# A change to a kernel

A Trainium2 kernel in raw Bass. Each change is traced through the code before it is run; then its result is given, and at the end why.

## The kernel

This version passes the check below. Lines that stand in the diff are not repeated here, as marked.

~~~python
import concourse.bass as bass
from concourse import mybir
from contextlib import ExitStack
P = 128
D_HALVES = 2
# ... lines 6 to 16 stand in the diff
    first, side = 0, fields // 2
    while side:
        yield first, side
        first += fields // 2 * side
        side //= 2
def rows_of_w1(fields, features):
    order, rows = field_order(fields), []
    for _, side in squares(fields):
        for b in range(fields // 2 // side):
            for a in range(2 * b * side, (2 * b + 1) * side):
                for c in range((2 * b + 1) * side, (2 * b + 2) * side):
                    i, j = sorted((order[a], order[c]))
                    rows.append(i * (fields - 1) - i * (i - 1) // 2 + j - i - 1)
    return rows + list(range(len(rows), features))
def build(nc, dense_ctx, ids, ids_by_field, table_row_numbers, tables, w1, b1, w2, b2, w3, y):
    f32, i32, u32, f32r = mybir.dt.float32, mybir.dt.int32, mybir.dt.uint32, mybir.dt.float32r
    ALU, ACT = mybir.AluOpType, mybir.ActivationFunctionType
    batch, fields = ids.shape
    width = tables[0].shape[1]
    ctx_width = dense_ctx.shape[1]
    h1, h2 = w1.shape[1], w2.shape[1]
    pairs_of_fields = fields * (fields - 1) // 2
    features = pairs_of_fields + ctx_width
    tiles = batch // P
    groups = P // QUAD
    firsts = fields - 1
    bank_groups = 8
    fills = groups // bank_groups
# ... lines 45 to 75 stand in the diff
        def psum(name, shape):
            return ctx.enter_context(nc.psum_tensor(name, shape, f32))
# ... lines 78 to 104 stand in the diff
        gram_out = [gram_ps[k][:, 0:bank_groups * TILED * firsts].rearrange("p (g n) -> p g n", g=bank_groups)
                    for k in range(2)]
# ... lines 107 to 120 stand in the diff
        ident_filled = sem("ident_filled")
        ident_ready = sem("ident_ready")
        transposed = [sem(f"transposed{h}") for h in range(D_HALVES)]
        emb_copied = [sem(f"emb_copied{h}") for h in range(D_HALVES)]
        gram_done = [sem(f"gram_done{k}") for k in range(2)]
        dots_copied = [sem(f"dots_copied{k}") for k in range(2)]
        dots_spread = sem("dots_spread")
        packed_ready = [sem(f"packed_ready{k}") for k in range(2)]
        turned = [sem(f"turned{k}") for k in range(2)]
        feat_copied = [sem(f"feat_copied{k}") for k in range(2)]
        layer1_done = [sem(f"layer1_done{k}") for k in range(2)]
        hid1_copied = [sem(f"hid1_copied{k}") for k in range(2)]
        layer2_done = [sem(f"layer2_done{k}") for k in range(2)]
        hid2_copied = [sem(f"hid2_copied{k}") for k in range(2)]
        layer3_done = sem("layer3_done")
        y_copied = sem("y_copied")
        y_stored = sem("y_stored")
        def wait(eng, s, value):
            if value > 0:
                eng.wait_ge(s, value)
        block = ctx.enter_context(nc.Block())
        @block.sync
# ... lines 143 to 222 stand in the diff
                    wait(pe, y_copied, t)
                else:
                    wait(pe, hid2_copied[1], t)
                for g in range(bank_groups):
                    s = (fill * bank_groups + g) * QUAD
                    for h in range(D_HALVES):
                        for c in range(0, QUAD, TILED):
                            own = emb_t[u][:, h, s + c:s + c + TILED, :]
                            last = nc.tensor.matmul(gram_out[k][c * fields:(c + TILED) * fields, g, :],
                                                    own.rearrange("p s f -> p (s f)"), own[:, :, 0:firsts],
                                                    start=(h == 0), stop=(h == D_HALVES - 1))
                last.then_inc(gram_done[k], 1)
            def turn(t):
# ... lines 236 to 242 stand in the diff
                                               ident[:])
                    if j == k1 // 2 - 1:
                        last.then_inc(turned[k], 1)
            def layer1(t):
                for k in range(2):
                    pe.wait_ge(feat_copied[k], t + 1)
                for m in range(m1):
                    k, at = m * 2 // m1, (m % (m1 // 2)) * P
                    for i in range(k1):
                        last = nc.tensor.matmul(mlp_ps[k][:, at:at + P], w1_sb[:, i, m * P:(m + 1) * P],
                                                feat_t[:, i, :], start=(i == 0), stop=(i == k1 - 1))
                    if m % (m1 // 2) == m1 // 2 - 1:
                        last.then_inc(layer1_done[k], 1)
            def layer2(t):
                for k in range(2):
                    pe.wait_ge(hid1_copied[k], t + 1)
                for m in range(m2):
                    for i in range(m1):
                        last = nc.tensor.matmul(mlp_ps[m][:, 0:P], w2_sb[:, i, m * P:(m + 1) * P],
                                                hid1_t[:, i, :], start=(i == 0), stop=(i == m1 - 1))
                    last.then_inc(layer2_done[m], 1)
            def layer3(t):
# ... lines 265 to 323 stand in the diff
            fill = 2 * turn_of_bank + k
            eng.wait_ge(gram_done[k], t * fills_each + turn_of_bank + 1)
            for s in range(QUAD):
                own, at = slice(s * fields, (s + 1) * fields), s % TILED * firsts
                last = copy(dots[own, :, fill * bank_groups:(fill + 1) * bank_groups].rearrange("p f g -> p g f"),
# ... lines 329 to 334 stand in the diff
                    seen = dots_t[:].rearrange("p (b x) -> p b x", b=count)[:, :, 0:side * fields]
                    seen = seen.rearrange("p b (i j) -> p b i j", j=fields)[:, :, :, side:2 * side]
                    to = packed[:, first:first + count * side * side]
                    last = copy(to.rearrange("p (b i j) -> p b i j", b=count, j=side), seen)
            last.then_inc(packed_ready[who], 1)
        def turn_copy(eng, k, copy, t):
            eng.wait_ge(turned[k], t + 1)
            half = slice(k * k1 // 2, (k + 1) * k1 // 2)
            copy(feat_t[:, half, :], mlp_ps[k][:, 0:k1 // 2 * P].rearrange("p (k s) -> p k s", s=P)
                 ).then_inc(feat_copied[k], 1)
        def layer1_copy(eng, k, bias_relu, t):
            eng.wait_ge(layer1_done[k], t + 1)
            for j in range(m1 // 2):
                m = k * m1 // 2 + j
                last = bias_relu(hid1_t[:, m, :], mlp_ps[k][:, j * P:(j + 1) * P], b1_sb[:, m:m + 1])
# ... lines 350 to 355 stand in the diff
            copy = nc.vector.tensor_copy
            def bias_relu(out, x, bias):
                return nc.vector.tensor_scalar(out, x, bias, 0.0, ALU.add, ALU.max)
            def split_table(n):
                dve.wait_ge(tables_high, n + 1)
# ... lines 361 to 418 stand in the diff
            def bias_relu(out, x, bias):
                return nc.scalar.activation(out, x, ACT.Relu, bias=bias)
            def high_table(n):
# ... lines 422 to 460 stand in the diff
    from concourse.bass_utils import run_bass_kernel_spmd
    nc = bacc.Bacc("TRN2", target_bir_lowering=False, num_devices=1)
    arrays, aps = {}, {}
    for name, a in list(inputs.items()):
        a = np.ascontiguousarray(a)
        inputs[name] = a
    inputs["ids_by_field"] = np.ascontiguousarray(inputs["ids"].T)
    rows = inputs[f"tbl_{SELECTED[0]}"].shape[0] // SELECT_CHUNKS
    numbers = np.arange(rows * SELECT_CHUNKS, dtype=np.float32)
    inputs["table_row_numbers"] = numbers.reshape(rows, SELECT_CHUNKS)
    inputs["W_top1"] = inputs["W_top1"][rows_of_w1(inputs["ids"].shape[1], inputs["W_top1"].shape[0])]
    for name, a in inputs.items():
        arrays[f"in_{name}"] = a
        aps[name] = nc.dram_tensor(f"in_{name}", a.shape, mybir.dt.from_np(a.dtype), kind="ExternalInput").ap()
    batch, fields = inputs["ids"].shape
    y = nc.dram_tensor("out_y", (batch, 1), mybir.dt.float32, kind="ExternalOutput").ap()
    build(nc, aps["dense_ctx"], aps["ids"], aps["ids_by_field"], aps["table_row_numbers"],
          [aps[f"tbl_{f}"] for f in range(fields)],
          aps["W_top1"], aps["b_top1"], aps["W_top2"], aps["b_top2"], aps["W_top3"], y)
    r = run_bass_kernel_spmd(nc, [arrays], core_ids=[0])
    return r.results[0]["out_y"]
~~~

## The check

Each version is built for the chip and then run in the instruction-level simulator with its race detector on. The run must end, and the outputs must be finite and agree with the reference within bounds. A version can fail by a data race, a semaphore race, a deadlock, NaN or inf, wrong values, a read of memory that it has not written, or a refusal by the build. The simulator fills memory that was never written with NaN and refuses most reads of bytes that still belong to an earlier tile. The race detector takes semaphore waits and drains, with what follows from them, as order. Queue order serves between TensorE's matmuls and transposes, except in the row-tile case below; on another engine it does not order a compute instruction's write after an earlier compute instruction's read, whatever the distance. It also counts as data races, when nothing orders them, two engines on one PSUM bank and 32-partition quadrant, reads included; two matmuls from different row tiles of one tiling mode into one bank and quadrant; and two Pool instructions in which different Q7 cores both read or both write the same 16 partitions, the cores being counted from each operand's start partition. A wait on an engine's compute instruction covers its earlier compute instructions. Most reads of SBUF or PSUM bytes last written under another tensor's name are refused, padding included.

## Change 1, to the kernel above

~~~diff
--- before.py
+++ after.py
@@ -6,11 +6,13 @@
 QUAD = 4
 PAIR = 2
 DMA = 16
-SELECTED = (22, 24, 27, 31)
+SELECTED = (19, 20, 22, 24, 27, 31)
 SELECT_CHUNKS = 8
-RING = 8
+RING = 13
+SPRAY = 16
 TILED = 2
-SPRAY = 16
+EARLY = 2
+AHEAD = 4
 def field_order(fields):
     return [f for f in range(fields) if f not in SELECTED] + list(SELECTED)
 def squares(fields):
@@ -45,31 +47,43 @@
     fills_each = fills // 2
     k1, m1, m2 = features // P, h1 // P, h2 // P
     assert width == D_HALVES * P and features == k1 * P and fields == groups == P // QUAD
-    assert k1 == 4 and m1 == 4 and m2 == 2 and tiles % PAIR == 0 and fills_each == 2 and fills == QUAD
+    assert k1 == 4 and m1 == 4 and m2 == 2 and tiles % PAIR == 0 and fills == 4
     order = field_order(fields)
     n_sel = len(SELECTED)
+    n_rows = fields - n_sel
     pair_cols = PAIR * P
     select_rows = tables[SELECTED[0]].shape[0] // SELECT_CHUNKS
+    part = SELECT_CHUNKS // 2
     sprayed_rows = select_rows // SPRAY * SPRAY
     assert all(tables[f].shape[0] == SELECT_CHUNKS * select_rows for f in SELECTED) and select_rows <= P
-    def places(t, k):
-        end = fields if t < PAIR else fields - n_sel
-        return range(k * QUAD, min((k + 1) * QUAD, end))
-    def quads(t):
-        return fields // QUAD if t < PAIR else -(-(fields - n_sel) // QUAD)
-    quads_before = [sum(quads(i) for i in range(t)) for t in range(tiles + 1)]
-    every_quad = [(t, k) for t in range(tiles) for k in range(quads(t))]
+    quads = -(-n_rows // QUAD)
+    def places(k):
+        return range(k * QUAD, min((k + 1) * QUAD, n_rows))
+    quad_sems = RING // QUAD + 1
+    every_quad = [(t, k) for t in range(tiles) for k in range(quads)]
+    def slots(g):
+        t, k = every_quad[g]
+        return [(t * n_rows + place) % RING for place in places(k)]
+    def quad_of_row(j):
+        t, place = divmod(j, n_rows)
+        return t * quads + place // QUAD
     def rows_landed(g):
-        return sum(len(places(*every_quad[i])) for i in range(g % RING, g + 1, RING))
-    early = n_sel // 2
+        return sum(len(places(every_quad[i][1])) for i in range(g % quad_sems, g + 1, quad_sems))
     def jobs(t):
-        p, at = (t + 1) // PAIR, range(0, early) if t % PAIR else range(early, n_sel)
-        return [(p, i) for i in at] if 1 <= p < tiles // PAIR else []
+        p, at = (t + 1) // PAIR, range(0, EARLY) if t % PAIR else range(EARLY, n_sel)
+        if t == 0:
+            at = range(0, n_sel)
+        return [(p, i) for i in at] if p < tiles // PAIR else []
     def job_number(p, i):
-        return (p - 1) * n_sel + i
-    n_jobs = (tiles // PAIR - 1) * n_sel
+        return p * n_sel + i
     def jobs_in_bank(bank, p):
-        return len(range(bank, p * n_sel, 2))
+        return len(range(bank, (p + 1) * n_sel, 2))
+    turns_at_start = quads + AHEAD
+    turns_odd, turns_even = 6, 8
+    def quad_turned(t, at):
+        pairs_before, odd = divmod(t - 1, PAIR)
+        g = turns_at_start + pairs_before * (turns_odd + turns_even) + odd * turns_odd + at
+        return g if g < len(every_quad) else None
     with ExitStack() as ctx:
         def sbuf(name, shape, dt=f32):
             return ctx.enter_context(nc.sbuf_tensor(name, shape, dt))
@@ -78,27 +92,29 @@
         def sem(name):
             return ctx.enter_context(nc.semaphore(name))
         ids_sb = sbuf("ids_sb", [P, tiles, fields], i32)
-        rows = [sbuf(f"rows{r}", [P, QUAD, width]) for r in range(RING)]
+        rows = sbuf("rows", [P, RING, width])
         emb_t = [sbuf(f"emb_t{u}", [P, D_HALVES, P, fields]) for u in range(PAIR)]
-        dots = sbuf("dots", [P, firsts, groups])
+        dots_sb = sbuf("dots", [P, firsts * groups])
+        dots = dots_sb[:].rearrange("p (f g) -> p f g", g=groups)
+        packed = dots_sb[:, 0:features]
         dots_t = sbuf("dots_t", [P, (fields + 1) * fields])
-        packed = sbuf("packed", [P, features])
-        feat_t = sbuf("feat_t", [P, k1, P])
-        hid1_t = sbuf("hid1_t", [P, m1, P])
+        feat_t = dots_t[:, 0:k1 * P].rearrange("p (k s) -> p k s", s=P)
+        hid1_t = dots_t[:, k1 * P:(k1 + m1) * P].rearrange("p (k s) -> p k s", s=P)
         hid2_t = sbuf("hid2_t", [P, m2, P])
-        y_sb = sbuf("y_sb", [P, PAIR])
+        y_sb = hid2_t[0:1, 0, :]
+        ctx_sb = sbuf("ctx_sb", [P, tiles, ctx_width])
         w1_sb = sbuf("w1_sb", [P, k1, h1])
         w2_sb = sbuf("w2_sb", [P, m1, h2])
         w3_sb = sbuf("w3_sb", [P, m2])
         b1_sb = sbuf("b1_sb", [P, m1])
         b2_sb = sbuf("b2_sb", [P, m2])
         ident = sbuf("ident", [P, P])
-        sel_raw = emb_t[1][0:select_rows].rearrange("p h s f -> p (h s f)")[
-            :, 0:n_sel * SELECT_CHUNKS * width].rearrange("p (n x) -> p n x", n=n_sel)
         sel_high = sbuf("sel_high", [select_rows, n_sel, SELECT_CHUNKS, width], f32r)
+        sel_at = -(-nc.sbuf_base // 32) * 32
         sel_low = sbuf("sel_low", [select_rows, n_sel, SELECT_CHUNKS, width], f32r)
+        sel_raw = nc.alloc_sbuf_tensor_at("sel_raw", [select_rows, n_sel, SELECT_CHUNKS * width], f32, offset=sel_at)
         sel_ids = [sbuf(f"sel_ids{s}", [P, pair_cols], i32) for s in range(2)]
-        onehot = [sbuf(f"onehot{s}", [select_rows, SELECT_CHUNKS, pair_cols], f32r) for s in range(2)]
+        onehot = sbuf("onehot", [select_rows, SELECT_CHUNKS, pair_cols], f32r)
         row_numbers = sbuf("row_numbers", [select_rows, SELECT_CHUNKS])
         tr_ps = [[psum(f"tr_ps{h}{b}", [P, QUAD, P]) for b in range(2)] for h in range(D_HALVES)]
         gram_ps = [psum(f"gram_ps{k}", [P, QUAD * P]) for k in range(2)]
@@ -107,14 +123,14 @@
         mlp_ps = gram_ps
         sel_ps = [psum(f"sel_ps{b}", [P, D_HALVES, pair_cols]) for b in range(2)]
         ids_loaded = [sem(f"ids_loaded{i}") for i in range(2)]
-        rows_loaded = [sem(f"rows_loaded{r}") for r in range(RING)]
+        rows_loaded = [sem(f"rows_loaded{r}") for r in range(quad_sems)]
         tables_loaded = [sem(f"tables_loaded{n}") for n in range(n_sel)]
         numbers_loaded = sem("numbers_loaded")
         tables_high = sem("tables_high")
         tables_split = sem("tables_split")
         sel_ids_loaded = [sem(f"sel_ids_loaded{s}") for s in range(2)]
-        onehot_built = sem("onehot_built")
-        selected = sem("selected")
+        onehot_built = [sem(f"onehot_built{s}") for s in range(2)]
+        half_selected = [sem(f"half_selected{s}") for s in range(2)]
         sel_copied = [[sem(f"sel_copied{b}{u}") for u in range(PAIR)] for b in range(2)]
         weights_loaded = sem("weights_loaded")
         ctx_loaded = sem("ctx_loaded")
@@ -143,80 +159,85 @@
         def _(sp):
             def load_sel_ids(p, i):
                 j = job_number(p, i)
-                wait(sp, onehot_built, j - 1)
+                wait(sp, onehot_built[1], j - 1)
                 f = SELECTED[i]
                 sp.dma_start(sel_ids[j % 2][:], ids_by_field[f:f + 1, p * pair_cols:(p + 1) * pair_cols]
                              .to_broadcast([P, pair_cols])).then_inc(sel_ids_loaded[j % 2], DMA)
-            def load_ctx(t):
-                wait(sp, turned[1], t)
-                sp.dma_start(packed[:, pairs_of_fields:], dense_ctx[t * P:(t + 1) * P, :]).then_inc(ctx_loaded, DMA)
-            def store_y(p):
-                sp.wait_ge(y_copied, (p + 1) * PAIR)
-                with nc.allow_non_contiguous_dma(reason="the results, a word per sample"):
-                    sp.dma_start(y[p * pair_cols:(p + 1) * pair_cols, :].rearrange("(u p) o -> p (u o)", p=P),
-                                 y_sb[:]).then_inc(y_stored, DMA)
+            def load_table(n):
+                table = tables[SELECTED[n]].rearrange("(p c) w -> p (c w)", c=SELECT_CHUNKS)
+                sp.dma_start(sel_raw[0:sprayed_rows, n, :], table[0:sprayed_rows, :]).then_inc(tables_loaded[n], DMA)
+                sp.dma_start(sel_raw[sprayed_rows:select_rows, n, :], table[sprayed_rows:select_rows, :]
+                             ).then_inc(tables_loaded[n], DMA)
             sp.dma_start(ids_sb[:, 0, :], ids[0:P, :]).then_inc(ids_loaded[0], DMA)
             sp.dma_start(ids_sb[:, 1:tiles, :], ids[P:batch, :].rearrange("(t p) f -> p t f", p=P)
                          ).then_inc(ids_loaded[1], DMA)
             sp.dma_start(row_numbers[:], table_row_numbers).then_inc(numbers_loaded, DMA)
-            for n, f in enumerate(SELECTED):
-                table = tables[f].rearrange("(p c) w -> p (c w)", c=SELECT_CHUNKS)
-                sp.dma_start(sel_raw[0:sprayed_rows, n, :], table[0:sprayed_rows, :]).then_inc(tables_loaded[n], DMA)
-                sp.dma_start(sel_raw[sprayed_rows:select_rows, n, :], table[sprayed_rows:select_rows, :]
-                             ).then_inc(tables_loaded[n], DMA)
-            for job in jobs(1):
+            for job in jobs(0)[:2]:
                 load_sel_ids(*job)
+            load_table(0)
+            for n in range(1, n_sel):
+                sp.wait_ge(rows_loaded[(n - 1) % quad_sems], rows_landed(n - 1) * DMA)
+                load_table(n)
             sp.dma_start(w1_sb[:], w1.rearrange("(k p) n -> p k n", p=P)).then_inc(weights_loaded, DMA)
             sp.dma_start(w2_sb[:], w2.rearrange("(k p) n -> p k n", p=P)).then_inc(weights_loaded, DMA)
+            sp.dma_start(ctx_sb[:], dense_ctx.rearrange("(t p) n -> p t n", p=P)).then_inc(ctx_loaded, DMA)
+            for job in jobs(0)[2:4]:
+                load_sel_ids(*job)
             with nc.allow_non_contiguous_dma(reason="columns of a few hundred words, once"):
                 sp.dma_start(w3_sb[:], w3.rearrange("(k p) o -> p (k o)", p=P)).then_inc(weights_loaded, DMA)
                 sp.dma_start(b1_sb[:], b1.rearrange("(k p) -> p k", p=P)).then_inc(weights_loaded, DMA)
                 sp.dma_start(b2_sb[:], b2.rearrange("(k p) -> p k", p=P)).then_inc(weights_loaded, DMA)
-            load_ctx(0)
+            for job in jobs(0)[4:]:
+                load_sel_ids(*job)
+            for job in jobs(1):
+                load_sel_ids(*job)
             for t in range(1, tiles + 1):
-                for job in jobs(t + 1):
+                sooner = 2 if t % PAIR else 1
+                for job in jobs(t + 1)[:sooner]:
                     load_sel_ids(*job)
-                if t < tiles:
-                    load_ctx(t)
-                if t % PAIR == 0:
-                    store_y(t // PAIR - 1)
-            sp.wait_ge(y_stored, DMA * (tiles // PAIR))
+                sp.wait_ge(y_copied, t)
+                sp.dma_start(y[(t - 1) * P:t * P, :].rearrange("s o -> o s"), y_sb).then_inc(y_stored, DMA)
+                for job in jobs(t + 1)[sooner:]:
+                    load_sel_ids(*job)
+            sp.wait_ge(y_stored, DMA * tiles)
         @block.gpsimd
         def _(pool):
             nc.gpsimd.memset(ident[:], 1.0).then_inc(ident_filled, 1)
             pool.wait_ge(ident_filled, 1)
             nc.gpsimd.affine_select(out=ident[:], in_=ident[:], compare_op=ALU.is_equal, fill=0.0, base=0,
                                     pattern=[[-1, P]], channel_multiplier=1).then_inc(ident_ready, 1)
+            freed = 0
             for g, (t, k) in enumerate(every_quad):
                 if k == 0 and t < 2:
                     pool.wait_ge(ids_loaded[t], DMA)
-                wait(pool, transposed[1], g - RING + 1)
-                for j, place in enumerate(places(t, k)):
+                for slot, place in zip(slots(g), places(k)):
+                    j = t * n_rows + place - RING
+                    if j >= 0 and quad_of_row(j) >= freed:
+                        freed = quad_of_row(j) + 1
+                        pool.wait_ge(transposed[1], freed)
                     f = order[place]
                     pool.indirect_dma_start(
-                        out=rows[g % RING][:, j, :], out_offset=None, in_=tables[f],
+                        out=rows[:, slot, :], out_offset=None, in_=tables[f],
                         in_offset=bass.IndirectOffsetOnAxis(ap=ids_sb[:, t, f:f + 1].bitcast(u32), axis=0),
-                    ).then_inc(rows_loaded[g % RING], DMA)
+                    ).then_inc(rows_loaded[g % quad_sems], DMA)
         @block.tensor
         def _(pe):
-            def transpose(t, k):
-                if k >= quads(t):
+            def transpose(g, h):
+                if g is None:
                     return
-                g = quads_before[t] + k
-                pe.wait_ge(rows_loaded[g % RING], rows_landed(g) * DMA)
-                for h in range(D_HALVES):
-                    wait(pe, emb_copied[h], g - 1)
-                    for j in range(len(places(t, k))):
-                        last = nc.tensor.transpose(tr_ps[h][g % 2][:, j, :], rows[g % RING][:, j, h * P:(h + 1) * P],
-                                                   ident[:])
-                    last.then_inc(transposed[h], 1)
+                if h == 0:
+                    pe.wait_ge(rows_loaded[g % quad_sems], rows_landed(g) * DMA)
+                wait(pe, emb_copied[h], g - 1)
+                for j, slot in enumerate(slots(g)):
+                    last = nc.tensor.transpose(tr_ps[h][g % 2][:, j, :], rows[:, slot, h * P:(h + 1) * P], ident[:])
+                last.then_inc(transposed[h], 1)
             def gram(t, fill):
                 u, k, turn_of_bank = t % PAIR, fill % 2, fill // 2
                 if fill == 0:
                     for h in range(D_HALVES):
-                        pe.wait_ge(emb_copied[h], quads_before[t + 1])
+                        pe.wait_ge(emb_copied[h], (t + 1) * quads)
                     for b in range(2):
-                        wait(pe, sel_copied[b][u], jobs_in_bank(b, t // PAIR))
+                        pe.wait_ge(sel_copied[b][u], jobs_in_bank(b, t // PAIR))
                 if turn_of_bank:
                     pe.wait_ge(dots_copied[k], t * fills_each + turn_of_bank)
                 elif k == 0:
@@ -236,7 +257,6 @@
                 for k in range(2):
                     pe.wait_ge(dots_copied[k], (t + 1) * fills_each)
                     pe.wait_ge(packed_ready[k], t + 1)
-                pe.wait_ge(ctx_loaded, (t + 1) * DMA)
                 for i in range(k1):
                     k, j = i * 2 // k1, i % (k1 // 2)
                     last = nc.tensor.transpose(mlp_ps[k][:, j * P:(j + 1) * P], packed[:, i * P:(i + 1) * P],
@@ -265,59 +285,108 @@
                 for k in range(2):
                     pe.wait_ge(hid2_copied[k], t + 1)
                 for i in range(m2):
-                    last = nc.tensor.matmul(mlp_ps[0][:, 0:1], hid2_t[:, i, :], w3_sb[:, i:i + 1],
+                    last = nc.tensor.matmul(mlp_ps[0][0:1, 0:P], w3_sb[:, i:i + 1], hid2_t[:, i, :],
                                             start=(i == 0), stop=(i == m2 - 1))
                 last.then_inc(layer3_done, 1)
-            def select(p, i):
+            def select(job, h):
+                if job is None:
+                    return
+                p, i = job
                 j = job_number(p, i)
-                if j == 0:
-                    pe.wait_ge(tables_split, n_sel)
-                pe.wait_ge(onehot_built, j + 1)
-                for u in range(PAIR):
-                    wait(pe, sel_copied[j % 2][u], j // 2)
-                for h in range(D_HALVES):
-                    for c in range(SELECT_CHUNKS):
+                if h == 0:
+                    if p == 0:
+                        pe.wait_ge(tables_split, i + 1)
+                    for u in range(PAIR):
+                        wait(pe, sel_copied[j % 2][u], j // 2)
+                for half in range(2):
+                    if h == 0:
+                        pe.wait_ge(onehot_built[half], j + 1)
+                    for c in range(half * part, (half + 1) * part):
                         for table in (sel_high, sel_low):
                             last = nc.tensor.matmul(sel_ps[j % 2][:, h, :], table[:, i, c, h * P:(h + 1) * P],
-                                                    onehot[j % 2][:, c, :], start=(c == 0 and table is sel_high),
+                                                    onehot[:, c, :], start=(c == 0 and table is sel_high),
                                                     stop=(c == SELECT_CHUNKS - 1 and table is sel_low))
-                last.then_inc(selected, 1)
-            def period(t):
-                turning = (lambda k: transpose(t, k)) if t < tiles else (lambda k: None)
-                now = jobs(t)
-                for fill in range(fills):
-                    turning(fill)
-                    gram(t - 1, fill)
-                turning(4)
-                for job in now[:1]:
-                    select(*job)
+                    if h == 1:
+                        last.then_inc(half_selected[half], 1)
+            def odd_period(t):
+                early = (jobs(t) + [None] * EARLY)[:EARLY]
+                def turning(at):
+                    for h in range(D_HALVES):
+                        transpose(quad_turned(t, at), h)
+                gram(t - 1, 0)
+                select(early[0], 0)
+                turning(0)
+                gram(t - 1, 1)
+                select(early[0], 1)
+                turning(1)
+                gram(t - 1, 2)
+                gram(t - 1, 3)
+                turning(2)
+                for h in range(D_HALVES):
+                    select(early[1], h)
                 turn(t - 1)
-                turning(5)
+                turning(3)
                 if t == 1:
                     pe.wait_ge(weights_loaded, 5 * DMA)
                 layer1(t - 1)
+                turning(4)
+                layer2(t - 1)
+                transpose(quad_turned(t, 5), 0)
+                layer3(t - 1)
+                transpose(quad_turned(t, 5), 1)
+            def even_period(t):
+                late = (jobs(t) + [None] * 4)[:4]
+                def turning(at):
+                    for h in range(D_HALVES):
+                        transpose(quad_turned(t, at), h)
+                gram(t - 1, 0)
+                gram(t - 1, 1)
+                turning(0)
+                gram(t - 1, 2)
+                gram(t - 1, 3)
+                turning(1)
+                for h in range(D_HALVES):
+                    select(late[0], h)
+                turn(t - 1)
+                turning(2)
+                layer1(t - 1)
+                turning(3)
+                layer2(t - 1)
+                select(late[1], 0)
+                layer3(t - 1)
+                select(late[1], 1)
+                turning(4)
+                for h in range(D_HALVES):
+                    select(late[2], h)
+                turning(5)
+                select(late[3], 0)
                 turning(6)
-                layer2(t - 1)
+                select(late[3], 1)
                 turning(7)
-                for job in now[1:]:
-                    select(*job)
-                layer3(t - 1)
             pe.wait_ge(ident_ready, 1)
-            for k in range(quads(0)):
-                transpose(0, k)
-            for t in range(1, tiles + 1):
-                period(t)
-        def emb_copy(eng, h, copy, t, k):
-            if t >= tiles or k >= quads(t):
+            first_jobs = jobs(0)
+            for g in range(turns_at_start):
+                for h in range(D_HALVES):
+                    transpose(g, h)
+                for job in first_jobs[g - 2:g - 1] if g >= 2 else []:
+                    for h in range(D_HALVES):
+                        select(job, h)
+            for t in range(1, tiles + 1, PAIR):
+                odd_period(t)
+                even_period(t + 1)
+        def emb_copy(eng, h, copy, g):
+            if g is None:
                 return
-            g, at = quads_before[t] + k, places(t, k)
+            (t, k) = every_quad[g]
+            at = places(k)
             eng.wait_ge(transposed[h], g + 1)
             copy(emb_t[t % PAIR][:, h, :, at[0]:at[-1] + 1].rearrange("p (g s) f -> p f s g", s=QUAD),
                  tr_ps[h][g % 2][:, 0:len(at), :].rearrange("p f (s g) -> p f s g", s=QUAD)
                  ).then_inc(emb_copied[h], 1)
-        def sel_copy(copy, p, i, u):
+        def sel_copy(copy, job, u):
+            p, i = job
             j = job_number(p, i)
-            copy(emb_t[u][:, :, :, fields - n_sel + i].rearrange("p h (g s) -> p h s g", s=QUAD),
+            copy(emb_t[u][:, :, :, n_rows + i].rearrange("p h (g s) -> p h s g", s=QUAD),
                  sel_ps[j % 2][:, :, u * P:(u + 1) * P].rearrange("p h (s g) -> p h s g", s=QUAD)
                  ).then_inc(sel_copied[j % 2][u], 1)
         def dots_copy(eng, k, copy, t, turn_of_bank):
@@ -329,6 +398,8 @@
                             gram_out[k][own, :, at:at + firsts])
             last.then_inc(dots_copied[k], 1)
         def pack_copy(who, copy, t):
+            if who == 0:
+                copy(packed[:, pairs_of_fields:], ctx_sb[:, t, :])
             for first, side in squares(fields):
                 if (side == fields // 2) == (who == 1):
                     count = fields // 2 // side
@@ -350,6 +421,8 @@
             last.then_inc(hid1_copied[k], 1)
         def layer2_copy(eng, k, bias_relu, t):
             eng.wait_ge(layer2_done[k], t + 1)
+            if k == 0:
+                wait(eng, y_stored, t * DMA)
             bias_relu(hid2_t[:, k, :], mlp_ps[k][:, 0:P], b2_sb[:, k:k + 1]).then_inc(hid2_copied[k], 1)
         @block.vector
         def _(dve):
@@ -361,58 +434,102 @@
                 nc.vector.tensor_tensor(sel_low[:, n].rearrange("p c w -> p (c w)"), sel_raw[:, n, :],
                                         sel_high[:, n].rearrange("p c w -> p (c w)").bitcast(f32), ALU.subtract
                                         ).then_inc(tables_split, 1)
-            def build_onehot(p, i, half):
-                j = job_number(p, i)
+            def build_onehot(job, half):
+                if job is None:
+                    return
+                j = job_number(*job)
                 if half == 0:
                     if j == 0:
                         dve.wait_ge(numbers_loaded, DMA)
                     dve.wait_ge(sel_ids_loaded[j % 2], (j // 2 + 1) * DMA)
-                    wait(dve, selected, j - 1)
-                part = SELECT_CHUNKS // 2
-                for c in range(half * part, (half + 1) * part):
-                    last = nc.vector.tensor_scalar(onehot[j % 2][:, c, :], sel_ids[j % 2][0:select_rows, :],
-                                                   row_numbers[:, c:c + 1], None, ALU.is_equal)
-                if half == 1:
-                    last.then_inc(onehot_built, 1)
+                wait(dve, half_selected[half], j)
+                for c in range(part):
+                    at = half * part + c
+                    last = nc.vector.tensor_scalar(onehot[:, at, :], sel_ids[j % 2][0:select_rows, :],
+                                                   row_numbers[:, at:at + 1], None, ALU.is_equal)
+                last.then_inc(onehot_built[half], 1)
             def spread(t):
                 for k in range(2):
                     dve.wait_ge(dots_copied[k], (t + 1) * fills_each)
-                nc.vector.transpose(dots_t[:, 0:firsts * fields], dots[:].rearrange("p f g -> p (f g)")
-                                    ).then_inc(dots_spread, 1)
-            def period(t):
-                halves = [(job, half) for job in jobs(t) for half in range(2)]
-                for k in range(fills):
-                    emb_copy(dve, 0, copy, t, k)
-                    if k % 2 == 0:
-                        dots_copy(dve, 0, copy, t - 1, k // 2)
-                    for job, half in halves[k:k + 1]:
-                        build_onehot(*job, half)
-                if t % PAIR == 0:
-                    for p, i in jobs(t - 1):
-                        dve.wait_ge(gram_done[1], t * fills_each)
-                        sel_copy(copy, p, i, 1)
-                emb_copy(dve, 0, copy, t, 4)
-                spread(t - 1)
-                dve.wait_ge(dots_spread, t)
-                pack_copy(0, copy, t - 1)
+                nc.vector.transpose(dots_t[:, 0:firsts * fields], dots_sb[:]).then_inc(dots_spread, 1)
+            def y_copy(t):
+                dve.wait_ge(layer3_done, t + 1)
+                copy(y_sb, mlp_ps[0][0:1, 0:P]).then_inc(y_copied, 1)
+            def turn_dots(t):
+                spread(t)
+                dve.wait_ge(dots_spread, t + 1)
+                pack_copy(0, copy, t)
+            def odd_period(t):
+                early = (jobs(t) + [None] * EARLY)[:EARLY]
+                next_late = (jobs(t + 1) + [None])[0]
+                def emb(at):
+                    emb_copy(dve, 0, copy, quad_turned(t, at))
+                dots_copy(dve, 0, copy, t - 1, 0)
+                emb(0)
+                build_onehot(early[1], 0)
+                build_onehot(early[1], 1)
+                emb(1)
+                dots_copy(dve, 0, copy, t - 1, 1)
+                emb(2)
+                turn_dots(t - 1)
                 turn_copy(dve, 0, copy, t - 1)
-                emb_copy(dve, 0, copy, t, 5)
+                emb(3)
                 layer1_copy(dve, 0, bias_relu, t - 1)
-                emb_copy(dve, 0, copy, t, 6)
+                build_onehot(next_late, 0)
+                emb(4)
                 layer2_copy(dve, 0, bias_relu, t - 1)
-                emb_copy(dve, 0, copy, t, 7)
-                dve.wait_ge(layer3_done, t)
-                if t % PAIR == 1:
-                    wait(dve, y_stored, (t - 1) // PAIR * DMA)
-                copy(y_sb[:, (t - 1) % PAIR:(t - 1) % PAIR + 1], mlp_ps[0][:, 0:1]).then_inc(y_copied, 1)
-            for k in range(quads(0)):
-                emb_copy(dve, 0, copy, 0, k)
-                if k >= 4 and k - 4 < n_sel:
-                    split_table(k - 4)
-            for t in range(1, tiles + 1):
-                if t == 1:
-                    dve.wait_ge(weights_loaded, 5 * DMA)
-                period(t)
+                build_onehot(next_late, 1)
+                emb(5)
+                y_copy(t - 1)
+            def even_period(t):
+                late = (jobs(t) + [None] * 4)[:4]
+                next_early = (jobs(t + 1) + [None])[0]
+                def emb(at):
+                    emb_copy(dve, 0, copy, quad_turned(t, at))
+                after = [late[i + 1] if late[i + 1:] and late[i + 1] else next_early if late[i] else None
+                         for i in range(4)]
+                dots_copy(dve, 0, copy, t - 1, 0)
+                emb(0)
+                dots_copy(dve, 0, copy, t - 1, 1)
+                for job in jobs(t - 1):
+                    dve.wait_ge(gram_done[1], t * fills_each)
+                    sel_copy(copy, job, 1)
+                emb(1)
+                turn_dots(t - 1)
+                turn_copy(dve, 0, copy, t - 1)
+                emb(2)
+                build_onehot(after[0], 0)
+                layer1_copy(dve, 0, bias_relu, t - 1)
+                build_onehot(after[0], 1)
+                emb(3)
+                layer2_copy(dve, 0, bias_relu, t - 1)
+                y_copy(t - 1)
+                build_onehot(after[1], 0)
+                build_onehot(after[1], 1)
+                emb(4)
+                build_onehot(after[2], 0)
+                build_onehot(after[2], 1)
+                emb(5)
+                emb(6)
+                build_onehot(after[3], 0)
+                build_onehot(after[3], 1)
+                emb(7)
+            first_jobs = jobs(0)
+            for half in range(2):
+                build_onehot(first_jobs[0], half)
+            next_jobs = first_jobs[1:] + jobs(1)[:1]
+            for g in range(turns_at_start):
+                emb_copy(dve, 0, copy, g)
+                if 1 <= g <= n_sel:
+                    split_table(g - 1)
+                for job in next_jobs[g - 2:g - 1] if g >= 2 else []:
+                    for half in range(2):
+                        build_onehot(job, half)
+            dve.wait_ge(weights_loaded, 5 * DMA)
+            dve.wait_ge(ctx_loaded, DMA)
+            for t in range(1, tiles + 1, PAIR):
+                odd_period(t)
+                even_period(t + 1)
         @block.scalar
         def _(act):
             copy = nc.scalar.copy
@@ -422,39 +539,66 @@
                 act.wait_ge(tables_loaded[n], 2 * DMA)
                 copy(sel_high[:, n].rearrange("p c w -> p (c w)"), sel_raw[:, n, :]).then_inc(tables_high, 1)
             def copy_selected(t, job):
-                act.wait_ge(selected, job_number(*job) + 1)
+                if job is None:
+                    return
+                act.wait_ge(half_selected[1], job_number(*job) + 1)
                 for u in range(1 if t % PAIR else PAIR):
-                    sel_copy(copy, *job, u)
-            def period(t):
-                now = jobs(t)
-                for k in range(fills):
-                    emb_copy(act, 1, copy, t, k)
-                    if k == 0 and t == 1:
-                        act.wait_ge(tables_split, n_sel)
-                    if k % 2 == 1:
-                        dots_copy(act, 1, copy, t - 1, k // 2)
-                emb_copy(act, 1, copy, t, 4)
-                act.wait_ge(dots_spread, t)
-                pack_copy(1, copy, t - 1)
+                    sel_copy(copy, job, u)
+            def turn_dots(t):
+                act.wait_ge(dots_spread, t + 1)
+                pack_copy(1, copy, t)
+            def odd_period(t):
+                early = (jobs(t) + [None] * EARLY)[:EARLY]
+                def emb(at):
+                    emb_copy(act, 1, copy, quad_turned(t, at))
+                emb(0)
+                dots_copy(act, 1, copy, t - 1, 0)
+                emb(1)
+                dots_copy(act, 1, copy, t - 1, 1)
+                emb(2)
+                if early[0]:
+                    act.wait_ge(gram_done[0], t * fills_each)
+                copy_selected(t, early[0])
+                turn_dots(t - 1)
                 turn_copy(act, 1, copy, t - 1)
-                emb_copy(act, 1, copy, t, 5)
-                for job in now[:1]:
-                    copy_selected(t, job)
+                copy_selected(t, early[1])
+                emb(3)
                 layer1_copy(act, 1, bias_relu, t - 1)
-                emb_copy(act, 1, copy, t, 6)
+                emb(4)
                 layer2_copy(act, 1, bias_relu, t - 1)
-                emb_copy(act, 1, copy, t, 7)
-                for job in now[1:]:
-                    copy_selected(t, job)
-            for k in range(quads(0)):
-                emb_copy(act, 1, copy, 0, k)
-                if k >= 3 and k - 3 < n_sel:
-                    high_table(k - 3)
-            act.wait_ge(tables_split, n_sel)
-            for t in range(1, tiles + 1):
-                if t == 1:
-                    act.wait_ge(weights_loaded, 5 * DMA)
-                period(t)
+                emb(5)
+            def even_period(t):
+                late = (jobs(t) + [None] * 4)[:4]
+                def emb(at):
+                    emb_copy(act, 1, copy, quad_turned(t, at))
+                dots_copy(act, 1, copy, t - 1, 0)
+                emb(0)
+                dots_copy(act, 1, copy, t - 1, 1)
+                emb(1)
+                turn_dots(t - 1)
+                turn_copy(act, 1, copy, t - 1)
+                copy_selected(t, late[0])
+                emb(2)
+                layer1_copy(act, 1, bias_relu, t - 1)
+                emb(3)
+                layer2_copy(act, 1, bias_relu, t - 1)
+                copy_selected(t, late[1])
+                emb(4)
+                emb(5)
+                copy_selected(t, late[2])
+                emb(6)
+                copy_selected(t, late[3])
+                emb(7)
+            for g in range(turns_at_start):
+                if g < n_sel:
+                    high_table(g)
+                emb_copy(act, 1, copy, g)
+                if 2 <= g < 2 + n_sel:
+                    copy_selected(0, jobs(0)[g - 2])
+            act.wait_ge(weights_loaded, 5 * DMA)
+            for t in range(1, tiles + 1, PAIR):
+                odd_period(t)
+                even_period(t + 1)
 def kernel(**inputs):
     import numpy as np
     import concourse.bacc as bacc
~~~

### Trace

1. Hunks in order.
- Constants: `SELECTED` grows to 6, `RING` becomes 13 row slots, `EARLY` 2, `AHEAD` 4.
- Schedule helpers: `n_rows` 26, `quads` 7, `quad_sems` 4, and `jobs(0)` now exists.
- Buffers: one `rows` tensor; `packed` inside `dots_sb`; `feat_t` and `hid1_t` inside `dots_t`; `y_sb` inside `hid2_t`; new `ctx_sb`; `sel_raw` placed at `sel_at`; one `onehot`.
- Semaphores: `onehot_built` and `half_selected` are split by half.
- SP loads and stores, Pool gather ring, PE, DVE and ACT orders are rewritten. Layer 3 gives a [1, 128] row.

2. Space, in bytes per partition. rows 13312, emb_t 65536, dots 3968, dots_t 4224, hid2 1024, w1 8192, w2 4096, small biases about 100 with padding, ident 512, sel_high and sel_low 98304, sel_ids 2048, onehot 8192, row_numbers 32: about 209540. `ids_sb` and `ctx_sb` add 192 per tile (ctx_width is 512 - 496 = 16). The Trainium skill leaves about 208 KiB, so 16 tiles give about 212612 and fit. The older layout, about 210530 plus 128 per tile, already bounds tiles near 18. The batch is not printed, but a power of two up to 16 tiles fits. PSUM is 4 + 2 + 2 = 8 banks.

3. Does `sel_raw` over `sel_low` break? `sel_at` is the base after `sel_high`, rounded up to 32, just where `sel_low` follows. Both rows are 6*8*256*4 = 49152 bytes. The DMA writes table n under `sel_raw`; ACT reads it (`high_table`); DVE waits `tables_high` n+1, reads `sel_raw[:, n, :]`, and writes the same bytes as `sel_low[:, n]`. This fp32 two-tensor operation runs at 1x, with exact overlap. PE reads only `sel_low`, after `tables_split` i+1. Each read has its own name as last writer. The alignment of the allocator is not printed; 32 is what the code assumes.

4. Gather ring. Row j uses slot j % 13 and waits for `transposed[1]` of row j-13. Quad 3 (rows 12..15) waits for quad 0; quad 4 starts at row 16, and row 3 is in quad 0. Can quad g+4 raise `rows_loaded[g%4]` before quad g has landed? First rows 24, 26, 30, 34, 38, 42 look back to rows 11, 13, 17, 21, 25, 29, in quads 2, 3, 4, 5, 6, 7: always quad g itself. So the counts cannot be met by later quads, and SP's waits before `load_table(n)` on quads 0..4 are safe too.

5. Turn schedule. Startup does g = 0..10; t=1 does 11..16; t=2 does 17..24; t=3 starts at 25. `gram(0)`, `gram(1)`, `gram(2)`, `gram(3)` need 7, 14, 21, 28 quads, against 11, 17, 25, 31 available. Tile 2 starts at g=14, which is `turning(3)` of t=1, after gram(0). Tile 3 starts at g=21, `turning(4)` of t=2, after gram(1). The emb copy waits `transposed`, which covers the gram reads. The last trips return None for g beyond the list.

6. Startup deadlock. DVE builds job 0 first. PE at g=2 selects job 0, needing `tables_split` 1 (DVE g=1) from ACT's `high_table(0)`. DVE g=2 builds job 1 after `half_selected` 1. PE g=4 selects job 2, needing `sel_copied[0]` 1 from ACT g=2 and `tables_split` 3 from DVE g=3, with `tables_high` 3 from ACT g=2. Job 5 at g=7 needs table 5, held by quad 4, which needs only transposes 0 and 1. Job 6 is built at DVE g=7 after job 5 is selected at PE g=7. No cycle.

7. Odd period, t=1. Job 6 uses its finished one-hot. Job 7 is built by DVE after `select(early[0], 1)`, and PE needs it only after gram 3. ACT writes emb_t[0] for tile 2 after `dots_copy` turn 1 (`gram_done[1]` >= 2) and after `gram_done[0]` >= 2, so all four fills are complete. DVE builds job 8 after job 7 is selected, which precedes `turn` on PE. T(5,0) precedes layer3, so DVE's emb(5) then `y_copy` cannot block it.

8. Even period, t=2. DVE waits `gram_done[1]` >= 4 before reading sel_ps for jobs 6, 7 with u=1. Can ACT still be reading that bank? Fill 3 waits `dots_copied[1]` >= 3, an ACT instruction of period 2, after ACT's copies of period 1. So the bank accesses are ordered. Job 8 then waits `sel_copied[0][u]` >= 4. Jobs 9, 10, 11 alternate: job 10 is built after job 9's second half, job 11 after job 10, job 12 after `select(late[3], 1)`, all before their PE use. T6 needs emb 22 (emb(4)) and T7 emb 23 (emb(5)); both are issued earlier on DVE and ACT.

9. SP. Loads 8 and 9 wait `onehot_built[1]` >= 7 and 8, met at startup and in t=1. Then y of tile 0 is stored, then 10 and 11 wait 9 and 10. In t=2 load 12 waits 11 (job 10), which needs job 9's select but not the next store. `layer2_copy` of tile 2 needs `y_stored` 32, stored right after load 12. In t=3 load 15 waits for job 13, built early in that period. No cycle. Only one y store is in flight at once.

10. Aliases. `pack_copy` overwrites `dots_sb[:, 0:512]` after `dots_spread`, on both engines. The next `dots_copy` waits `gram_done`, behind `turn` on PE. `turn_copy` writes dots_t 0..511 after `turned`, and `turn` waits both `packed_ready`, so both pack reads are done. hid1 at 512..1023 waits `layer1_done`. The next `spread` waits `dots_copied`, behind layers 1 and 2 on PE. The pack view reaches 15*66 + 1 = 991, inside the transposed 992 columns.

11. `y_sb` is partition 0 of `hid2_t[:, 0, :]`. `y_copy` waits `layer3_done`, after its reads; the next writer waits `y_stored` t*16. Layer 3's operands are [128, 1] and [128, 128], output [1, 128] in one bank; gram fill 0 waits `y_copied`. `ctx_loaded` is now waited by DVE before its copies.

12. `sel_ps` holds two groups per bank, h=0 then h=1. By the Trainium skill the second `start` clears bits but not data, and h=0 is already complete. `onehot` half 0 is rewritten only after `half_selected[0]`, issued in the h=1 pass.

13. Tables 19 and 20 must match the size assert; their sizes are not printed. No fault follows from the printed lines. The riskiest new access is `sel_low` written over `sel_raw`, closed by `dve.wait_ge(tables_high, n + 1)` and the equal layouts. The forecast is a pass, with residual doubt over placement, space and table sizes.

Verdict before the run: it passes the check (chance of passing: 85 in 100).

### Result

The version passed the check. It also gave the right result on a Trainium2 chip.

## Why change 1 passed

A near version deadlocked:

~~~text
DeadlockException: Deadlock detected!
simulate(): machine quiescent with 17 timeline(s) still parked — deadlock:
  core 0 I-2205: parked on SemWait { wait: SyncWait { sync_type: semaphore, id: 150, ant_name: Some("hid2_copied0"), wait_mode: sem_ge_imm, wait_value: Some(1), wait_reg: None }, receive_overhead_ns: 12 }
  core 0 I-450: parked on SemWait { wait: SyncWait { sync_type: semaphore, id: 130, ant_name: Some("transposed1"), wait_mode: sem_ge_imm, wait_value: Some(17), wait_reg: None }, receive_overhead_ns: 8 }
[cut]
~~~

From that version to this one (the hunks that bear on the fault; 6 others are left out):

~~~diff
--- before.py
+++ after.py
@@ -189,9 +190,14 @@
             for job in jobs(0)[4:]:
                 load_sel_ids(*job)
+            for job in jobs(1):
+                load_sel_ids(*job)
             for t in range(1, tiles + 1):
-                for job in jobs(t):
+                sooner = 2 if t % PAIR else 1
+                for job in jobs(t + 1)[:sooner]:
                     load_sel_ids(*job)
                 sp.wait_ge(y_copied, t)
                 sp.dma_start(y[(t - 1) * P:t * P, :].rearrange("s o -> o s"), y_sb).then_inc(y_stored, DMA)
+                for job in jobs(t + 1)[sooner:]:
+                    load_sel_ids(*job)
             sp.wait_ge(y_stored, DMA * tiles)
         @block.gpsimd
~~~

The easiest place to break is the id load for job 8. In `odd_period(1)` DVE runs `build_onehot(next_late, 0)` before `layer2_copy(dve, 0, bias_relu, t - 1)`. That build waits `sel_ids_loaded` for job 8, since `jobs(2)` begins there.

The printed order keeps it right: `for job in jobs(t + 1)[:sooner]:`, with `sooner` 2 for odd t, issues loads 8 and 9 before `sp.wait_ge(y_copied, t)`. Their waits, `onehot_built[1]` at 7 and 8, are met by jobs 6 and 7, built at startup and early in t=1.

The near version loads `jobs(t)` in trip t. Trip 1 loads only jobs 6 and 7, then waits `y_copied` 1; job 8 comes in trip 2. DVE waits for job 8 before `layer2_copy`, PE waits in `layer3(0)` for `hid2_copied0` 1 (the parked I-2205), and `y_copied` needs `layer3`. That closes the circle. I-450, on `transposed1` 17, fits: quad 16's second half is issued after `layer3`; ACT's `emb(5)` and Pool's gather ring both come to wait for that count, and the message does not say which of them I-450 is. The DVE and SP entries are cut.

The circle is read from the code, as in-order queues with a circular wait; the message reports the deadlock and the wait on `hid2_copied0`.

The trace in hindsight. Step 9 decided it: it ran SP's loads against the stores and found 8 and 9 ahead of the wait on `y_copied` 1. Step 7 placed job 8's build after job 7's select, though it left the id load to step 9.

Recounted: the ring look-back, turn counts, job waits, space sum and pack reach of 991. 

Steps 2, 3 and 13 rested on the unprinted batch, allocator placement and table sizes; the pass settles that the kernel fits and that the placement and the size assert hold for this input. The chip run gave the right result as well.

To carry over. When a consumer is moved one period earlier on its queue, check that the DMA queue issues its load before any wait on a result that the consumer's queue produces only afterwards.
